# A change to a kernel

A Trainium2 kernel in raw Bass. Each change is traced through the code before it is run; then its result is given, and at the end why.

## The inputs

From the reference program:

~~~python
kernel_name = 'mk_seq_preln_d1_jaxref_r4_9e9750'
~~~

The reference program's inputs, by name, type and shape:

~~~text
L0_attn_X: float32 [2, 2048, 256]
L0_attn_Wq: float32 [256, 256]
L0_attn_Wv: float32 [256, 256]
L0_attn_q_norm_w: float32 [16, 16]
L0_attn_v_norm_w: float32 [16, 16]
L0_ffn_Wg: float32 [256, 32]
L0_ffn_W1: float32 [32, 256, 128]
L0_ffn_W2: float32 [32, 128, 256]
L0_ffn_W3: float32 [32, 256, 128]
L0_ffn_Ws1: float32 [256, 256]
L0_ffn_Ws2: float32 [256, 256]
L0_ffn_Ws3: float32 [256, 256]
~~~

## The kernel

This version passes the check below. Parts that the changes do not touch are left out, as marked.

~~~python
from contextlib import ExitStack
import concourse.bass as bass
from concourse import mybir
F32 = mybir.dt.float32
F16 = mybir.dt.float16
I32 = mybir.dt.int32
U32 = mybir.dt.uint32
ALU = mybir.AluOpType
ACT = mybir.ActivationFunctionType
AX_X = mybir.AxisListType.X
P = 128
LN_EPS = 1e-5
# ... lines 13 to 19 left out
        self.r3 = t % 3
        self.r4 = t % 4
        self.r8 = t % 8
        self.p = t // 2
        self.pb = self.p % 2
def pipelined(n, depth, step):
    for i in range(n + depth):
        def tile_of(skew, more=0):
            return Tile(i - skew) if 0 <= i - skew < n + more else None
# ... lines 29 to 31 left out
def wait(eng, sem, count, most=None):
    if count > 0:
        eng.wait_ge(sem, count if most is None else min(count, most))
def build(nc, X, Wq, Wv, q_norm_w, v_norm_w, Wg, W1, W2, W3, Ws1, Ws2, Ws3, out):
    B, L, D = X.shape
    H, d = q_norm_w.shape
# ... lines 38 to 41 left out
    NT = T // P
    NTB = L // P
    KC = D // P
    FC = FS // P
# ... lines 46 to 51 stand in the diff
    PADS_FROM = 8
    PADS_BY = PADS_FROM + 48
    NE = 3 * (E + 1)
    STR = T + P
    RW = D + E + E
    DST = D + E
    ROWS = T * TOP_K
    NR = 2 * H + 2
    EARLY = 5
    AHEAD1 = 5
    LAG = 3
    HG = P // d
    NP_ = H // 2
    PB = 24
    ZC = 32
# ... lines 67 to 76 stand in the diff
        return P + 2 * (j - NU) + h if mixed(j) else j
    def mixed_among(n):
# ... lines 79 to 89 left out
    ctx = ExitStack()
    with ctx:
        def sb(name, shape, dt=F32):
            return ctx.enter_context(nc.sbuf_tensor(name, shape, dt))
        def pb(name):
            return ctx.enter_context(nc.psum_tensor(name, [P, 512], F32))
        def sem(name):
            return ctx.enter_context(nc.semaphore(name))
# ... lines 98 to 102 left out
        xall = sb("xall", [P, NT, D])
# ... lines 104 to 108 left out
        ident = sb("ident", [P, P])
        tri = sb("tri", [P, P])
        wqc = sb("wqc", [P, KC])
        wvc = sb("wvc", [P, KC])
# ... lines 113 to 116 left out
        head_mask = sb("head_mask", [P, KC, P])
        tri16 = sb("tri16", [P, P], F16)
# ... lines 119 to 132 left out
        mv2, mv1 = mv[:, 0:8], mv[:, 8:8 + NT]
# ... lines 134 to 141 left out
        st2 = sb("st2", [P, 6])
        nb = sb("nb", [P, 2, 2])
        ss = sb("ss", [P, 4, NR])
        rr = sb("rr", [P, 2, NR])
# ... lines 146 to 149 left out
        w_bd = sb("w_bd", [P, 2, KC * P])
# ... lines 151 to 165 left out
        cut = [0]
        def part(width):
# ... lines 168 to 180 stand in the diff
        wq_in = s_sb.rearrange("p j g r l -> p (j g r l)")[:, 0:512].rearrange("p (k c) -> p k c", k=2)
        wv_in = s_sb.rearrange("p j g r l -> p (j g r l)")[:, 512:1024].rearrange("p (k c) -> p k c", k=2)
# ... lines 183 to 186 left out
        xr = xg
# ... lines 188 to 195 left out
        def w13_staged(j):
# ... lines 197 to 233 left out
        blk = sb("blk", [P, 2])
        ejc = sb("ejc", [P, 2])
# ... lines 236 to 256 stand in the diff
        y_out = [sem(f"y_out{b}") for b in range(8)]
        parts_in = [sem(f"parts_in{b}") for b in range(PB)]
# ... lines 259 to 261 left out
        QT = TG // P
        HEAD_CONSTS = 13
# ... lines 264 to 270 stand in the diff
        def _(sp):
            sp.dma_start(xall[:, 0:4, :], x_tiles[:, 0:4, :]).then_inc(S["x_first"], 16)
            sp.dma_start(wq_in, Wq.rearrange("(k p) c -> p k c", p=P)).then_inc(S["w_in"], 16)
            sp.dma_start(wv_in, Wv.rearrange("(k p) c -> p k c", p=P)).then_inc(S["w_in"], 16)
            sp.dma_start(xall[:, 4:8, :], x_tiles[:, 4:8, :]).then_inc(S["x_second"], 16)
            for wc, w in ((wqc, q_norm_w), (wvc, v_norm_w)):
# ... lines 277 to 300 left out
            def store_pad(e):
                sp.reg_load(pad_at[e % 4], pad_i[0:1, e:e + 1])
                at = nc.s_assert_within(sp.snap(pad_at[e % 4]), 0, E * STR, skip_runtime_bounds_check_because="a place of the table")
# ... lines 304 to 307 left out
            for j in range(NJ):
# ... lines 309 to 312 left out
                if mixed(j):
                    for h in range(2):
                        r = block_at[(2 * j + h) % 4]
                        sp.reg_load(r, brow[0:1, column(j, h):column(j, h) + 1])
                        at = nc.s_assert_within(sp.snap(r), 0, E * STR, skip_runtime_bounds_check_because="a half block of the table")
                        sp.dma_start(xg[h * HB:(h + 1) * HB, j % 8, :], xs[bass.ds(at, HB)]).then_inc(loaded[j % 8], 16)
                else:
                    r = block_at[j % 4]
                    sp.reg_load(r, brow[0:1, column(j):column(j) + 1])
                    at = nc.s_assert_within(sp.snap(r), 0, E * STR, skip_runtime_bounds_check_because="a block of the table")
# ... lines 323 to 343 left out
        def _(pool):
            def pool_wait(sem, count):
                wait(pool, sem, count)
            pool.memset(ident[:], 0.0).then_inc(S["ident_done"], 1)
            pool.wait_ge(S["ident_done"], 1)
            pool.affine_select(out=ident[:], in_=ident[:], compare_op=ALU.not_equal, fill=1.0, base=0,
                               pattern=[[-1, P]], channel_multiplier=1).then_inc(S["ident_done"], 1)
            c = [0]
            def chain(ins):
                c[0] += 1
                ins.then_inc(S["consts_pool"], 1)
                pool.wait_ge(S["consts_pool"], c[0])
# ... lines 356 to 368 left out
            chain(pool.affine_select(out=tri[:], in_=tri[:], compare_op=ALU.is_ge, fill=0.0, base=0,
                                     pattern=[[1, P]], channel_multiplier=-1))
            chain(pool.memset(head_mask[:], 1.0))
            for base, mult in ((0, 1), (d - 1, -1)):
                for g in range(KC):
                    v = head_mask[:, g, :].rearrange("p (h e) -> p h e", e=d)
                    chain(pool.affine_select(out=v, in_=v, compare_op=ALU.is_ge, fill=0.0, base=base,
                                             pattern=[[-d * mult, HG], [0, d]], channel_multiplier=mult))
# ... lines 377 to 382 left out
            chain(pool.affine_select(out=tri16[:], in_=tri16[:], compare_op=ALU.is_ge, fill=0.0, base=-1,
                                     pattern=[[1, P]], channel_multiplier=-1))
# ... lines 385 to 388 left out
            def scatter(a, k):
                pool.indirect_dma_start(out=xs, out_offset=bass.IndirectOffsetOnAxis(ap=posi[:, a.r8, k:k + 1], axis=0),
                                        in_=xr[:, a.r8, :], in_offset=None).then_inc(scattered[a.r8], 16)
            def step(tile_of):
                if (a := tile_of(9)) is not None:
                    pool_wait(S["xr_done"], a.t + 1)
                    pool_wait(S["prob_done"], a.p + 1)
                    pool_wait(S["dest_done"], a.t + 1)
                    pool_wait(S["pos_done"], a.p + 1)
# ... lines 398 to 408 stand in the diff
                    scatter(a, 3)
            pipelined(NT, 9, step)
            pool.wait_ge(S["ys_zeroed"], 16 * ZC)
            for j in range(NJ):
                pool.wait_ge(S["y_done"], j + 1)
                wait(pool, S["y2_done"], mixed_among(j + 1))
# ... lines 415 to 421 left out
        def _(act):
            act.preload_act_table_set("natural_log_exp_and_others")
            def normalise(t):
                if t < EARLY:
                    wait(act, S["nb1_done"], (t + 2) // 3 + 1)
                    bias, scale = nb1[:, t:t + 1], rs1[:, t:t + 1]
# ... lines 428 to 447 stand in the diff
                if (a := tile_of(6)) is not None:
                    wait(act, S["x2T_ps"], a.t + 1)
                    wait(act, S["xnT_ps"], a.t + 6, NT)
                    act.copy(x2T_all[:, :, a.t * P:(a.t + 1) * P], pT0[:, 0:D].rearrange("p (g m) -> p g m", g=KC)
                             ).then_inc(S["x2T_done"], 1)
                    if a.t == NT - 2:
                        act.wait_ge(S["ot_ps"], NT)
                        act.dma_start(w2[:], W2.rearrange("e p c -> p e c")).then_inc(S["w2_in"], 16)
                if (a := closing(tile_of(8))) is not None:
                    wait(act, S["nmx_done"], a.p + 1)
# ... lines 458 to 486 stand in the diff
                    wait(act, S["vm_done"], a.p)
                    act.copy(rk[:].rearrange("p h e -> p (h e)"), pT0[:, D:D + 2 * E]).then_inc(S["rk_done"], 1)
                if (a := closing(tile_of(7))) is not None:
# ... lines 490 to 492 left out
                    act.copy(lg[:, a.pb].rearrange("p h e -> p (h e)"), pT0[:, P:P + 2 * E]).then_inc(S["lg_done"], 1)
                if (a := closing(tile_of(6))) is not None:
# ... lines 495 to 502 stand in the diff
                    first = 0 if a.t < NT else 2 * H
                    wait(act, S["ss_done"], a.t + 1, NT)
                    wait(act, S["var2_done"], a.t + 1 - LAG)
                    act.activation(lnm[:, first:NR], ss[:, a.r4, first:NR], ACT.Ln, bias=eps_col[:]).then_inc(S["ln_done"], 1)
                if (a := closing(tile_of(7))) is not None:
                    wait(act, S["max_done"], 2 * a.p + 2)
                    act.activation(nmx[:, a.pb, :], m8[:, :, 0], ACT.Copy, scale=-1.0).then_inc(S["nmx_done"], 1)
                if (a := tile_of(1, LAG)) is not None:
                    first = 0 if a.t < NT else 2 * H
                    wait(act, S["ln_done"], a.t + 1)
                    wait(act, S["rms_done"], a.t)
                    act.activation(guess[:, first:NR], lnm[:, first:NR], ACT.Exp, scale=-0.5).then_inc(S["guess_done"], 1)
                if (a := closing(tile_of(7))) is not None:
                    wait(act, S["nmx_done"], a.p + 1)
# ... lines 517 to 530 stand in the diff
                wait(act, S["h_ps"], FC * g + m + 1)
# ... lines 532 to 621 left out
        def _(pe):
# ... lines 623 to 630 left out
            for k in range(KC):
                for n, w in enumerate((wq_in, wv_in)):
                    for o in range(KC):
                        at = n * D + o * P
# ... lines 635 to 637 left out
            def shared_half(g, m, n):
                for k in range(KC):
                    last = pe.matmul(h_bank(g, m, n)[:], ws13[:, k, n, m * P:(m + 1) * P],
                                     x2T_all[:, k, g * TG:(g + 1) * TG], start=(k == 0), stop=(k == KC - 1))
                if n == 1:
                    last.then_inc(S["h_ps"], 1)
            def shared_h(g, m):
                pe.wait_ge(S["gsh_done"], FC * (g - 1) + m + 1)
                shared_half(g, m, 0)
                shared_half(g, m, 1)
            def shared_z(g):
                pe.wait_ge(S["gsh_done"], FC * (g + 1))
                for q in range(QT):
                    wait(pe, S["z_done"], min(QT * g + q - 1, QT * LATE))
                    wait(pe, S["summed"], QT * (g - LATE) + q - 1)
                    for m in range(FC):
# ... lines 654 to 744 stand in the diff
                if (a := closing(tile_of(5))) is not None:
# ... lines 746 to 753 stand in the diff
                            last = pe.matmul(pT0[32 * j:32 * j + 32, 0:P], wg[:, k, :],
                                             x2T_all[:, k, (a.t - 1 + h) * P:(a.t + h) * P], start=True, stop=True,
                                             skip_group_check=True)
# ... lines 757 to 790 stand in the diff
            pe.matmul(pT0[:, 0:E], ones16[:], mcum[:, 0, 0, :], start=True, stop=True).then_inc(S["cnt_ps"], 1)
            pe.wait_ge(S["x2T_done"], NT)
            pe.wait_ge(S["silu_done"], 1)
            shared_half(1, 1, 1)
            pe.wait_ge(S["silu_done"], 2)
            shared_half(2, 0, 0)
# ... lines 797 to 891 left out
        def _(dve):
            c = [0]
            def chain(ins):
                c[0] += 1
                ins.then_inc(S["consts_dve"], 1)
                dve.wait_ge(S["consts_dve"], c[0])
# ... lines 898 to 948 left out
            dve.wait_ge(S["consts_pool"], HEAD_CONSTS + 1)
            dve.wait_ge(S["wc_in"], 64)
            dve.wait_ge(S["ident_done"], 2)
            halves = ident[:].rearrange("p (h k e) -> p h k e", h=2, k=KC)
            chain(dve.tensor_tensor(pick.rearrange("p (h e) -> p h e", h=2), halves[:, :, 0, :], halves[:, :, 1, :], ALU.add))
            for r in range(2):
# ... lines 955 to 968 stand in the diff
                    wait(dve, S["rank_ps"], a.p)
                    dve.tensor_tensor(mcum[:, 1 - a.pb, 0, :], mcum[:, a.pb, 1, :], mask[:, a.pb, 1, :], ALU.add
                                      ).then_inc(S["mcum_done"], 1)
                if (a := tile_of(5)) is not None:
                    wait(dve, S["rms_done"], a.t + 1 + LAG)
                    wait(dve, S["xr_done"], a.t - 1)
                    wait(dve, S["xn_done"], a.t - 2 + AHEAD1 + 1, NT)
                    if a.t + AHEAD1 < NT:
                        dve.scalar_tensor_tensor(out=nb[:, a.b, :], in0=pair(a.t, 0), scalar=-1.0, in1=rr[:, (a.t + LAG) % 2, 2 * H:NR],
                                                 op0=ALU.mult, op1=ALU.mult).then_inc(S["nb2_done"], 1)
                    else:
                        dve.scalar_tensor_tensor(out=nb[:, a.b, 0:1], in0=mv2[:, a.t % 8, 0:1], scalar=-1.0,
                                                 in1=rr[:, (a.t + LAG) % 2, 2 * H:2 * H + 1], op0=ALU.mult, op1=ALU.mult
# ... lines 982 to 1012 stand in the diff
                if (a := tile_of(4)) is not None:
                    wait(dve, S["mean2"], a.t + 1)
                    wait(dve, S["ln_done"], a.t)
                    if a.t + AHEAD1 < NT:
                        wait(dve, S["mean1"], a.t + AHEAD1 + 1)
                        dve.tensor_scalar(ss[:, (a.t + LAG) % 4, 2 * H:NR], pair(a.t, 1), LN_EPS - RMS_EPS, None, ALU.add
                                          ).then_inc(S["var2_done"], 1)
# ... lines 1020 to 1025 stand in the diff
                    dve.tensor_reduce(ss[:, a.r4, 0:2 * H], sq.rearrange("p (h e) -> p h e", e=d), AX_X, ALU.add
                                      ).then_inc(S["ss_done"], 1)
                if (a := closing(tile_of(7))) is not None:
                    wait(dve, S["lg_done"], a.p + 1)
                    wait(dve, S["nmx_done"], a.p)
                    dve.max(m8[:, 0, :], lg[:, a.pb, 0, :]).then_inc(S["max_done"], 1)
# ... lines 1032 to 1035 left out
                if (a := closing(tile_of(8))) is not None:
                    wait(dve, S["rin_done"], a.p + 1)
                    wait(dve, S["xr_done"], a.t + 1)
                    dve.tensor_tensor(xr[:, a.r8 - 1:a.r8 + 1, D:D + E], ex[:, a.pb], rin[:].unsqueeze(2).to_broadcast([P, 2, E]),
                                      ALU.mult).then_inc(S["prob_done"], 1)
                if (a := closing(tile_of(7))) is not None:
                    wait(dve, S["lg_done"], a.p + 1)
                    wait(dve, S["nmx_done"], a.p)
                    dve.max(m8[:, 1, :], lg[:, a.pb, 1, :]).then_inc(S["max_done"], 1)
# ... lines 1045 to 1059 stand in the diff
                    wait(dve, S["max_done"], 2 * a.p + 2)
                    dve.tensor_copy(v8[:, :, 0:TOP_K], m8[:, :, 0:TOP_K]).then_inc(S["v8_done"], 1)
                if (a := tile_of(1, LAG)) is not None:
                    cols = slice(0 if a.t < NT else 2 * H, NR)
                    wait(dve, S["guess_done"], a.t + 1)
                    dve.scalar_tensor_tensor(out=newt[:, 0, cols], in0=ss[:, a.r4, cols], scalar=RMS_EPS, in1=guess[:, cols],
# ... lines 1066 to 1096 left out
                if (a := closing(tile_of(8))) is not None:
                    wait(dve, S["mask_done"], a.p + 1)
                    dve.tensor_tensor_scan(xr[:, a.r8, DST:DST + E], ones_f[:, 0:E], mask[:, a.pb, 1, :],
                                           dst_f[:, a.t:a.t + 1], ALU.mult, ALU.add).then_inc(S["dest_done"], 1)
                if (a := closing(tile_of(7))) is not None:
                    wait(dve, S["repl_done"], 2 * a.p + 2)
                    wait(dve, S["rank_ps"], a.p - 1)
                    dve.tensor_tensor(mask[:, a.pb], lgr[:], lg[:, a.pb], ALU.not_equal).then_inc(S["mask_done"], 1)
# ... lines 1105 to 1119 stand in the diff
                wait(dve, S["z_ps"], QT * (g - 1))
                dve.tensor_tensor(gsh[:, g % 2, m, :], sg[:, m, :], h_bank(g, m, 1)[:], ALU.mult).then_inc(S["gsh_done"], 1)
# ... lines 1122 to 1137 left out
                dve.tensor_tensor(xall[:, t, :], xall[:, t, :], parts_bank(t)[:, 0:D], ALU.add).then_inc(S["half_sum"], 1)
                wait(dve, S["half_sum"], t + 1)
                dve.tensor_tensor(xall[:, t, :], xall[:, t, :], parts_bank(t)[:, D:2 * D], ALU.add).then_inc(S["added"], 1)
# ... lines 1141 to 1217 left out
                    dve.tensor_copy(geT[:, a.b, :], (pT1, pO)[a.b][:, 0:P]).then_inc(S["gT_done"], 1)
# ... lines 1219 to 1221 left out
                        dve.tensor_tensor(sg[:, 0, :], sg[:, 0, :], h_bank(NPRE, 0, 1)[:], ALU.mult).then_inc(S["kept"], 1)
# ... lines 1223 to 1327 left out
~~~

## The check

Each version is built for the chip and then run in the instruction-level simulator with its race detector on. The run must end, and the outputs must be finite and agree with the reference within bounds. A version can fail by a data race, a semaphore race, a deadlock, NaN or inf, wrong values, a read of memory that it has not written, or a refusal by the build. The simulator fills memory that was never written with NaN and refuses most reads of bytes that still belong to an earlier tile.

## Change 1, to the kernel above

~~~diff
--- before.py
+++ after.py
@@ -46,6 +46,7 @@
     PAIRS = T * TOP_K
     CAP = CAP_FACTOR * PAIRS // E
     HB = P // 2
+    CH = P // 2
     NM = E // 2
     NU = PAIRS // P
     NJ = NU + NM
@@ -67,10 +68,10 @@
     TG = 512
     NG = T // TG
     assert D == 256 and d == 16 and F == 128 and FS == 256 and E == 32
-    def banks_copied(t):
-        return t
-    def banks_masked(t):
-        return 3 * t
+    def scores_masked(t):
+        return 2 * t
+    def states_summed(t, c=0):
+        return 2 * t + c
     def mixed(j):
         return j >= NU
     def column(j, h=0):
@@ -168,13 +169,13 @@
             cut[0] += width
             assert cut[0] <= E * D
             return arena[:, cut[0] - width:cut[0]]
-        s_sb = part(2048).rearrange("p (j g r l) -> p j g r l", j=4, g=2, r=2)
+        s_sb = part(1024).rearrange("p (j g r l) -> p j g r l", j=4, g=2, r=2)
         sq = part(512)
         qm = part(512).rearrange("p (r g l) -> p r g l", r=2, g=2)
         qn = part(512).rearrange("p (b c) -> p b c", b=2)
         qT = part(512).rearrange("p (b g l) -> p b g l", b=2, g=2)
         vp = part(2 * NP_ * 3 * d).rearrange("p (b n k e) -> p b n k e", b=2, n=NP_, k=3)
-        xn = part(3 * 256).rearrange("p (b c) -> p b c", b=3)
+        xn = part(4 * 256).rearrange("p (b c) -> p b c", b=4)
         xnT = part(3 * 256).rearrange("p (b g m) -> p b g m", b=3, g=2)
         oT = part(256).rearrange("p (g l) -> p g l", g=2)
         wqv = part(KC * 512).rearrange("p (k c) -> p k c", k=KC)
@@ -236,21 +237,27 @@
         erow = head_mask[0:1].rearrange("p g c -> p (g c)").bitcast(I32)
         brow = w_bd[0:1, 0, :].bitcast(I32)
         pT0, pT1, pQV, pO = pb("pT0"), pb("pT1"), pb("pQV"), pb("pO")
-        pS = [pb(f"pS{j}") for j in range(4)]
-        early = {(1, 0, 0): pQV, (1, 0, 1): pO, (1, 1, 0): pT1, (1, 1, 1): pS[0], (2, 0, 0): pS[2], (2, 0, 1): pS[1],
-                 (2, 1, 0): pS[3], (2, 1, 1): pT1, (3, 0, 0): pS[2], (3, 0, 1): pS[3],
+        pS_all = ctx.enter_context(nc.psum_tensor("pS", [P, 4, 512], F32))
+        pS = [pS_all[:, j, :] for j in range(4)]
+        pQT, pOT = pS_all[:, 1, 256:512], pS_all[:, 0, 256:512]
+        pO_chunks = pS_all[:, 2:4, 256:256 + KC * CH].rearrange("p c (g l) -> p c g l", g=KC)
+        early = {(0, 0, 0): pS[1], (0, 0, 1): pS[3], (0, 1, 0): pS[2], (0, 1, 1): pS[0],
+                 (1, 0, 0): pQV, (1, 0, 1): pO, (1, 1, 0): pT1, (1, 1, 1): pS[1], (2, 0, 0): pS[2], (2, 0, 1): pS[3],
+                 (2, 1, 0): pS[0], (2, 1, 1): pT1, (3, 0, 0): pS[2], (3, 0, 1): pS[3],
                  (3, 1, 0): pT0, (3, 1, 1): pQV}
+        def carry(b, c):
+            return w_bd[:, b, c * P:(c + 1) * P].rearrange("p (g j e) -> p g j e", g=KC, j=2)
         def h_bank(g, m, n):
             return early.get((g, m, n), pS[2 * m + n])
         names = """x_first x_second x_third x_rest w_in wc_in wg_in ident_done consts_pool consts_dve zeros_dve wt_ps wt_done
             stats1 mean1 var1_done rstd1 nb1_done xn_done xnT_ps xnT_done qv_ps sq_done ss_done ln_done guess_done newta newtb rms_done
-            qn_done v_done qT_ps qm_done qT_done state_ps state_done scores_ps masked o1_ps o_ps oT_done
+            qn_done v_done qT_ps qm_done qT_done state_ps carried scores_ps masked o1_ps o_ps oT_done
             ot_ps x2_done stats2 mean2 var2_done nb2_done xr_done x2T_ps x2T_done lgT_ps lgT_done logits_ps
             lg_done max_done nmx_done v8_done repl_done exp_done rin_done prob_done mask_done
             mcum_done rank_ps rk_done vm_done p8_done pos_done dest_done ys_zeroed
             w13_in w2_in ws_in h_ps silu_done gsh_done z_ps z_done
             cnt_ps tabs pads_known spare_stored tab_blk row_ps erow_done brow_done
-            xT_ps xT_done hb_ps sge_done ge_done gT_ps gT_done y_ps y_done parts_sum parts_copied half_sum added summed s_copied masked_pool padded w13_staged w2_staged y2_done kept""".split()
+            xT_ps xT_done hb_ps sge_done ge_done gT_ps gT_done y_ps y_done parts_sum parts_copied half_sum added summed padded w13_staged w2_staged y2_done kept""".split()
         S = {n: sem(n) for n in names}
         scattered = [sem(f"scattered{b}") for b in range(8)]
         loaded = [sem(f"loaded{b}") for b in range(8)]
@@ -264,7 +271,7 @@
         ROOTS = [(0, 1), (1, 3), (4, EARLY - 4)]
         LATE = NG - 2
         POOL_CONSTS = 19
-        DVE_CONSTS = 20
+        DVE_CONSTS = 22
         NP2 = NT // 2
         block = ctx.enter_context(nc.Block())
         @block.sync
@@ -398,11 +405,6 @@
                     scatter(a, 0)
                 if (a := tile_of(9)) is not None:
                     scatter(a, 1)
-                if (a := tile_of(2)) is not None:
-                    pool_wait(S["s_copied"], banks_copied(a.t) + 1)
-                    v = s_sb[:, 1].rearrange("p g r l -> p (g r) l")
-                    pool.affine_select(out=v, in_=v, compare_op=ALU.is_ge, fill=0.0, base=0,
-                                       pattern=[[0, 4], [1, P]], channel_multiplier=-1).then_inc(S["masked_pool"], 1)
                 if (a := tile_of(9)) is not None:
                     scatter(a, 2)
                 if (a := tile_of(9)) is not None:
@@ -428,20 +430,16 @@
                 else:
                     wait(act, S["nb2_done"], t - AHEAD1 + 1)
                     bias, scale = nb[:, (t - AHEAD1) % 2, 1:2], rr[:, (t - AHEAD1 + LAG) % 2, NR - 1:NR]
-                wait(act, S["state_ps"], t - 2)
-                act.activation(xn[:, t % 3, :], xall[:, t, :], ACT.Identity, bias=bias, scale=scale).then_inc(S["xn_done"], 1)
+                wait(act, S["state_ps"], states_summed(t - 3))
+                act.activation(xn[:, t % 4, :], xall[:, t, :], ACT.Identity, bias=bias, scale=scale).then_inc(S["xn_done"], 1)
             normalise(0)
             for k in range(KC):
                 act.wait_ge(S["wt_ps"], k + 1)
                 act.copy(wqv[:, k, :], (pT0, pT1)[k][:]).then_inc(S["wt_done"], 1)
-            def copy_scores(a, j):
-                wait(act, S["scores_ps"], 4 * a.t + j + 1)
-                wait(act, S["o_ps"], a.t)
-                act.copy(s_sb[:, j].rearrange("p g r l -> p (g r l)"), pS[j][:]).then_inc(S["s_copied"], 1)
             def step(tile_of):
                 if (a := tile_of(1)) is not None:
                     wait(act, S["xnT_ps"], a.t + 1)
-                    wait(act, S["scores_ps"], 4 * (a.t - 2))
+                    wait(act, S["scores_ps"], a.t - 2)
                     act.copy(xnT[:, a.r3], pT0[:, D:2 * D].rearrange("p (g m) -> p g m", g=KC)).then_inc(S["xnT_done"], 1)
                     if a.t == 0:
                         normalise(1)
@@ -458,29 +456,29 @@
                     wait(act, S["prob_done"], a.p - 1)
                     act.activation(ex[:, a.pb, 1, :], lg[:, a.pb, 1, :], ACT.Exp, bias=nmx[:, a.pb, 1:2], scale=1.0,
                                    accum_out=se[:, a.pb, 1:2]).then_inc(S["exp_done"], 1)
-                if (a := tile_of(3)) is not None:
-                    copy_scores(a, 1)
+                if (a := tile_of(0)) is not None and a.t > 1:
+                    normalise(a.t)
+                if (a := tile_of(5)) is not None:
+                    wait(act, S["nb2_done"], a.t + 1)
+                    wait(act, scattered[a.r8], 64 * (a.t // 8))
+                    act.activation(xr[:, a.r8, 0:D], xall[:, a.t, :], ACT.Identity, bias=nb[:, a.b, 0:1],
+                                   scale=rr[:, (a.t + LAG) % 2, 2 * H:2 * H + 1]).then_inc(S["xr_done"], 1)
                 if (a := tile_of(2)) is not None:
                     wait(act, S["qT_ps"], a.t + 1)
-                    wait(act, S["scores_ps"], 4 * a.t)
+                    wait(act, S["scores_ps"], a.t)
                     for r in range(2):
                         for g in range(KC):
-                            last = act.activation(qm[:, r, g, :], pT0[:, g * P:(g + 1) * P], ACT.Copy,
+                            last = act.activation(qm[:, r, g, :], pQT[:, g * P:(g + 1) * P], ACT.Copy,
                                                   scale=mwq[:, r, g:g + 1])
                     last.then_inc(S["qm_done"], 1)
                 if (a := tile_of(2)) is not None:
                     wait(act, S["qT_ps"], a.t + 1)
                     wait(act, S["o1_ps"], a.t - 1)
-                    act.copy(qT[:, a.b], pT0[:, 0:D].rearrange("p (g m) -> p g m", g=KC)).then_inc(S["qT_done"], 1)
-                if (a := tile_of(5)) is not None:
-                    wait(act, S["nb2_done"], a.t + 1)
-                    wait(act, scattered[a.r8], 64 * (a.t // 8))
-                    act.activation(xr[:, a.r8, 0:D], xall[:, a.t, :], ACT.Identity, bias=nb[:, a.b, 0:1],
-                                   scale=rr[:, (a.t + LAG) % 2, 2 * H:2 * H + 1]).then_inc(S["xr_done"], 1)
+                    act.copy(qT[:, a.b], pQT.rearrange("p (g m) -> p g m", g=KC)).then_inc(S["qT_done"], 1)
                 if (a := tile_of(1)) is not None:
                     wait(act, S["qv_ps"], a.t + 1)
                     wait(act, S["ss_done"], a.t)
-                    act.activation(sq, pQV[:], ACT.Square, scale=float(d) ** -0.5).then_inc(S["sq_done"], 1)
+                    act.activation(sq, (pQV, pO)[a.b][:], ACT.Square, scale=float(d) ** -0.5).then_inc(S["sq_done"], 1)
                 if (a := closing(tile_of(8))) is not None:
                     wait(act, S["rank_ps"], a.p + 1)
                     wait(act, S["lgT_ps"], a.p + 2, NP2)
@@ -495,8 +493,15 @@
                     wait(act, S["lgT_ps"], a.p + 1)
                     wait(act, S["logits_ps"], a.p)
                     act.copy(lgT[:], pT0[:, 0:P]).then_inc(S["lgT_done"], 1)
-                if (a := tile_of(0)) is not None and a.t > 1:
-                    normalise(a.t)
+                if (a := tile_of(3)) is not None:
+                    wait(act, S["o_ps"], a.t + 1)
+                    wait(act, S["ot_ps"], a.t)
+                    if a.t == 0:
+                        act.wait_ge(S["wc_in"], 64)
+                    for g in range(KC):
+                        last = act.activation(oT[:, g, :].rearrange("p (c l) -> p c l", c=2), pO_chunks[:, :, g, :], ACT.Copy,
+                                              scale=wvc[:, g:g + 1])
+                    last.then_inc(S["oT_done"], 1)
                 if (a := tile_of(1, LAG)) is not None:
                     if a.t == 0:
                         act.wait_ge(S["consts_dve"], DVE_CONSTS)
@@ -517,14 +522,6 @@
                     wait(act, S["prob_done"], a.p - 1)
                     act.activation(ex[:, a.pb, 0, :], lg[:, a.pb, 0, :], ACT.Exp, bias=nmx[:, a.pb, 0:1], scale=1.0,
                                    accum_out=se[:, a.pb, 0:1]).then_inc(S["exp_done"], 1)
-                if (a := tile_of(3)) is not None:
-                    wait(act, S["o_ps"], a.t + 1)
-                    wait(act, S["ot_ps"], a.t)
-                    if a.t == 0:
-                        act.wait_ge(S["wc_in"], 64)
-                    for g in range(KC):
-                        last = act.activation(oT[:, g, :], pO[:, g * P:(g + 1) * P], ACT.Copy, scale=wvc[:, g:g + 1])
-                    last.then_inc(S["oT_done"], 1)
             pipelined(NT, 8, step)
             act.preload_act_table(ACT.Silu)
             def half_silu(g, m):
@@ -654,91 +651,98 @@
                         last = pe.matmul((pQV, pO)[q % 2][:, 0:D], gsh[:, g % 2, m, q * P:(q + 1) * P], ws2[:, m, :],
                                          start=(m == 0), stop=(m == FC - 1))
                     last.then_inc(S["z_ps"], 1)
+            def add_to_state(a, c):
+                wait(pe, S["v_done"], a.t + 1)
+                wait(pe, S["carried"], states_summed(a.t, c))
+                for g in range(KC):
+                    for j in range(4):
+                        last = pe.matmul(pT1[32 * j:32 * j + 32, g * 2 * d:(g + 1) * 2 * d],
+                                         xn[c * CH:(c + 1) * CH, a.r4, g * P + 32 * j:g * P + 32 * j + 32],
+                                         vp[c * CH:(c + 1) * CH, a.b, 4 * g + j, 0:3:2, :],
+                                         start=(a.t % NTB == 0 and c == 0 and g == 0), stop=True, skip_group_check=True)
+                last.then_inc(S["state_ps"], 1)
             def step(tile_of):
                 if (a := tile_of(5)) is not None:
                     if a.t == NT - 3:
-                        pe.wait_ge(S["masked"], banks_masked(NT))
-                        pe.wait_ge(S["s_copied"], banks_copied(NT))
+                        pe.wait_ge(S["masked"], scores_masked(NT))
                         shared_half(0, 0, 0)
                     wait(pe, S["xr_done"], a.t + 1)
-                    wait(pe, S["qT_done"], a.t + 4, NT)
-                    wait(pe, S["qm_done"], a.t + 4, NT)
                     wait(pe, S["lg_done"], (a.t - 1) // 2)
                     wait(pe, S["rk_done"], (a.t - 2) // 2)
                     wait(pe, S["lgT_done"], a.t // 2)
+                    wait(pe, S["x2T_done"], a.t)
+                    wait(pe, S["xnT_done"], a.t + 5, NT)
                     for c in range(KC):
                         last = pe.transpose(pT0[:, c * P:(c + 1) * P], xr[:, a.r8, c * P:(c + 1) * P], ident[:])
                     last.then_inc(S["x2T_ps"], 1)
                     if a.t == NT - 2:
                         shared_half(0, 1, 0)
                     if a.t == NT - 1:
+                        pe.wait_ge(S["x2_done"], NT)
                         shared_half(0, 1, 1)
                 if (a := tile_of(0)) is not None:
                     wait(pe, S["xn_done"], a.t + 1)
-                    wait(pe, S["qT_done"], a.t - 1)
-                    wait(pe, S["qm_done"], a.t - 1)
+                    wait(pe, S["xnT_done"], a.t)
+                    wait(pe, S["x2T_done"], a.t - 5)
                     for g in range(KC):
-                        last = pe.transpose(pT0[:, D + g * P:D + (g + 1) * P], xn[:, a.r3, g * P:(g + 1) * P], ident[:])
+                        last = pe.transpose(pT0[:, D + g * P:D + (g + 1) * P], xn[:, a.r4, g * P:(g + 1) * P], ident[:])
                     last.then_inc(S["xnT_ps"], 1)
                 if (a := tile_of(2)) is not None:
                     if a.t == 0:
                         pe.wait_ge(S["consts_dve"], DVE_CONSTS)
                     wait(pe, S["qm_done"], a.t + 1)
-                    wait(pe, S["masked"], banks_masked(a.t))
-                    wait(pe, S["s_copied"], banks_copied(a.t))
+                    wait(pe, S["qT_done"], a.t + 1)
+                    wait(pe, S["oT_done"], a.t)
+                    wait(pe, S["x2_done"], a.t - 1)
                     for g in range(KC):
-                        for j in range(4):
-                            last = pe.matmul(pS[j][:, g * 256:(g + 1) * 256], xnT[32 * j:32 * j + 32, a.r3, g, :],
-                                             qm[32 * j:32 * j + 32, :, g, :], start=(g == 0), stop=True,
-                                             skip_group_check=True)
-                            if g == KC - 1:
-                                last.then_inc(S["scores_ps"], 1)
-                if (a := tile_of(3)) is not None:
-                    wait(pe, S["oT_done"], a.t + 1)
-                    for g in range(KC):
-                        last = pe.transpose(pO[:, D + g * P:D + (g + 1) * P], oT[:, g, :], ident[:])
-                    last.then_inc(S["ot_ps"], 1)
-                    if a.t == NT - 2:
-                        pe.wait_ge(S["state_done"], NT - 1)
-                        shared_half(1, 1, 0)
-                    if a.t == NT - 1:
-                        shared_half(0, 0, 1)
+                        for c in range(2):
+                            for j in range(4):
+                                last = pe.matmul(pS[j][c * CH:(c + 1) * CH, g * P:(g + 1) * P],
+                                                 xnT[32 * j:32 * j + 32, a.r3, g, c * CH:(c + 1) * CH],
+                                                 qm[32 * j:32 * j + 32, :, g, c * CH:(c + 1) * CH],
+                                                 start=(g == 0), stop=True, skip_group_check=True)
+                    last.then_inc(S["scores_ps"], 1)
+                if (a := tile_of(0)) is not None:
+                    wait(pe, S["xnT_done"], a.t + 1)
+                    wait(pe, S["qn_done"], a.t - 1)
+                    wait(pe, S["v_done"], a.t - 1)
+                    pe.matmul((pQV, pO)[a.b][:], xnT[:, a.r3, 0, :], wqv[:, 0, :], start=True, stop=False)
                 if (a := tile_of(1)) is not None:
                     if a.t == 0:
                         keep_busy(2, 512)
                     wait(pe, S["qn_done"], a.t + 1)
-                    wait(pe, S["x2T_done"], a.t - 3)
-                    wait(pe, S["xnT_done"], a.t + 2, NT)
+                    wait(pe, S["masked"], scores_masked(a.t - 1) + 1)
                     for g in range(KC):
-                        last = pe.transpose(pT0[:, g * P:(g + 1) * P], qn[:, a.b, g * P:(g + 1) * P], ident[:])
+                        last = pe.transpose(pQT[:, g * P:(g + 1) * P], qn[:, a.b, g * P:(g + 1) * P], ident[:])
                     last.then_inc(S["qT_ps"], 1)
                     if a.t == NT - 1:
                         pe.wait_ge(S["ws_in"], 48)
-                        pe.wait_ge(S["v_done"], NT)
+                        pe.wait_ge(S["v_done"], NT - 1)
                         shared_half(1, 0, 0)
                 if (a := tile_of(0)) is not None:
-                    wait(pe, S["xnT_done"], a.t + 1)
-                    wait(pe, S["qn_done"], a.t)
-                    wait(pe, S["v_done"], a.t)
-                    for k in range(KC):
-                        last = pe.matmul(pQV[:], xnT[:, a.r3, k, :], wqv[:, k, :], start=(k == 0), stop=(k == KC - 1))
-                    last.then_inc(S["qv_ps"], 1)
+                    pe.matmul((pQV, pO)[a.b][:], xnT[:, a.r3, 1, :], wqv[:, 1, :], start=False, stop=True).then_inc(S["qv_ps"], 1)
+                if (a := tile_of(3)) is not None:
+                    wait(pe, S["oT_done"], a.t + 1)
+                    wait(pe, S["masked"], scores_masked(a.t + 1) + 1, scores_masked(NT))
+                    for g in range(KC):
+                        last = pe.transpose(pOT[:, g * P:(g + 1) * P], oT[:, g, :], ident[:])
+                    last.then_inc(S["ot_ps"], 1)
+                    if a.t == NT - 1:
+                        shared_half(0, 0, 1)
                 if (a := closing(tile_of(6))) is not None:
                     if a.t == NT - 1:
-                        pe.wait_ge(S["x2_done"], NT)
+                        pe.wait_ge(S["v_done"], NT)
                         shared_half(1, 0, 1)
                     wait(pe, S["lgT_done"], a.p + 1)
                     wait(pe, S["x2T_done"], a.t + 2, NT)
-                    wait(pe, S["qT_done"], a.t + 6, NT)
-                    wait(pe, S["qm_done"], a.t + 6, NT)
+                    wait(pe, S["xnT_done"], a.t + 7, NT)
                     pe.matmul(pT0[:, P:P + 2 * E], lgT[:], pick, start=True, stop=True).then_inc(S["logits_ps"], 1)
                 if (a := closing(tile_of(7))) is not None:
                     wait(pe, S["mask_done"], a.p + 1)
                     wait(pe, S["mcum_done"], 2 * a.p + 1)
                     wait(pe, S["lg_done"], a.p + 1)
                     wait(pe, S["x2T_done"], a.t + 3, NT)
-                    wait(pe, S["qT_done"], a.t + 7, NT)
-                    wait(pe, S["qm_done"], a.t + 7, NT)
+                    wait(pe, S["xnT_done"], a.t + 8, NT)
                     pe.matmul(pT0[:, D:D + 2 * E], tri16[:], mask[:, a.pb].rearrange("p h e -> p (h e)"), start=True, stop=False)
                     pe.matmul(pT0[:, D:D + 2 * E], ones16[:], mcum[:, a.pb].rearrange("p h e -> p (h e)"), start=False, stop=True
                               ).then_inc(S["rank_ps"], 1)
@@ -746,8 +750,7 @@
                     if a.t == 1:
                         pe.wait_ge(S["wg_in"], 16)
                     wait(pe, S["x2T_done"], a.t + 1)
-                    wait(pe, S["qT_done"], a.t + 5, NT)
-                    wait(pe, S["qm_done"], a.t + 5, NT)
+                    wait(pe, S["xnT_done"], a.t + 6, NT)
                     for h in range(2):
                         for k in range(KC):
                             j = KC * h + k
@@ -757,34 +760,35 @@
                     last.then_inc(S["lgT_ps"], 1)
                 if (a := tile_of(2)) is not None:
                     wait(pe, S["qT_done"], a.t + 1)
-                    wait(pe, S["state_done"], a.t)
-                    wait(pe, S["x2_done"], a.t)
+                    wait(pe, S["carried"], states_summed(a.t, 1))
+                    wait(pe, S["masked"], scores_masked(a.t + 1))
                     for g in range(KC):
-                        for j in range(4):
-                            at = g * P + 32 * j
-                            last = pe.matmul(pO[32 * j:32 * j + 32, g * P:(g + 1) * P], w_bd[:, a.b, at:at + 32], qT[:, a.b, g, :],
-                                             start=(g == 0), stop=False, skip_group_check=True)
+                        for turn in range(2):
+                            for j in range(4):
+                                i = j // 2
+                                c = (i + turn) % 2
+                                last = pe.matmul(pO_chunks[32 * j:32 * j + 32, c, g, :], carry(a.b, c)[i * CH:(i + 1) * CH, g, j % 2, :],
+                                                 qT[i * CH:(i + 1) * CH, a.b, g, c * CH:(c + 1) * CH],
+                                                 start=(g == 0), stop=False, skip_group_check=True)
                     last.then_inc(S["o1_ps"], 1)
                 if (a := tile_of(2)) is not None and a.t < NT - 1:
-                    wait(pe, S["v_done"], a.t + 1)
-                    wait(pe, S["state_done"], a.t)
-                    for g in range(KC):
-                        for j in range(4):
-                            last = pe.matmul(pT1[32 * j:32 * j + 32, g * 2 * d:(g + 1) * 2 * d],
-                                             xn[:, a.r3, g * P + 32 * j:g * P + 32 * j + 32], vp[:, a.b, 4 * g + j, 0:3:2, :],
-                                             start=(a.t % NTB == 0 and g == 0), stop=True, skip_group_check=True)
-                    last.then_inc(S["state_ps"], 1)
+                    add_to_state(a, 1)
                 if (a := tile_of(2)) is not None:
-                    wait(pe, S["v_done"], a.t + 1)
-                    wait(pe, S["masked"], banks_masked(a.t + 1))
-                    wait(pe, S["masked_pool"], banks_copied(a.t + 1))
+                    pe.wait_ge(S["o1_ps"], a.t + 1)
                     for g in range(KC):
                         for r in range(2):
-                            for j in range(4):
-                                last = pe.matmul(pO[32 * j:32 * j + 32, g * P:(g + 1) * P],
-                                                 vp[:, a.b, 4 * g + j, r:r + 2, :], s_sb[:, j, g, r, :],
-                                                 start=False, stop=(r == 1), skip_group_check=True)
+                            for c in range(2):
+                                for j in range(4):
+                                    last = pe.matmul(pO_chunks[32 * j:32 * j + 32, c, g, :],
+                                                     vp[c * CH:(c + 1) * CH, a.b, 4 * g + j, r:r + 2, :],
+                                                     s_sb[c * CH:(c + 1) * CH, j, g, r, :],
+                                                     start=False, stop=(r == 1), skip_group_check=True)
                     last.then_inc(S["o_ps"], 1)
+                if (a := tile_of(1)) is not None:
+                    add_to_state(a, 0)
+                if (a := tile_of(2)) is not None and a.t == NT - 1:
+                    pe.wait_ge(S["carried"], states_summed(NT - 1, 1))
+                    shared_half(1, 1, 0)
             pipelined(NT, 7, step)
             pe.wait_ge(S["mcum_done"], NT)
             pe.wait_ge(S["rk_done"], NP2)
@@ -955,14 +959,31 @@
                 chain(dve.tensor_scalar(mwq[:, r, :], wqc[:], par_f[:, r:r + 1], None, ALU.mult))
             for g in range(KC):
                 chain(dve.tensor_scalar(head_mask[:, g, :], head_mask[:, g, :], wqc[:, g:g + 1], None, ALU.mult))
+            chain(dve.tensor_copy(head_mask[CH:P, :, 0:CH], head_mask[CH:P, :, CH:P]))
+            chain(dve.tensor_copy(tri[CH:P, 0:CH], tri[CH:P, CH:P]))
             chain(dve.tensor_copy(padrow[:, DST:DST + E], pdst_i[:]))
             assert c[0] == DVE_CONSTS
             bias1(2)
-            def mask_scores(a, j):
-                wait(dve, S["scores_ps"], 4 * a.t + j + 1)
+            def mask_scores(a, half):
+                banks = slice(2 * half, 2 * half + 2)
+                wait(dve, S["scores_ps"], a.t + 1)
                 wait(dve, S["o_ps"], a.t)
-                dve.tensor_tensor(s_sb[:, j].rearrange("p g r l -> p (g r) l"), pS[j][:].rearrange("p (n l) -> p n l", l=P),
-                                  tri[:].unsqueeze(1).to_broadcast([P, 4, P]), ALU.mult).then_inc(S["masked"], 1)
+                dve.tensor_tensor(s_sb[:, banks].rearrange("p j g r l -> p j (g r) l"),
+                                  pS_all[:, banks, 0:4 * CH].rearrange("p j (n l) -> p j n l", l=CH),
+                                  tri[:, 0:CH].unsqueeze(1).unsqueeze(1).to_broadcast([P, 2, 4, CH]), ALU.mult).then_inc(S["masked"], 1)
+            def carry_state(t, c):
+                if c == 0:
+                    wait(dve, S["state_ps"], states_summed(t))
+                    wait(dve, S["o1_ps"], t - 1)
+                else:
+                    wait(dve, S["state_ps"], states_summed(t, 1))
+                    wait(dve, S["o1_ps"], t - 1)
+                if c == 0 and t % NTB == 0:
+                    dve.memset(carry(t % 2, 0), 0.0).then_inc(S["carried"], 1)
+                else:
+                    dve.tensor_tensor(carry(t % 2, c),
+                                      pT1[:, 0:KC * 2 * d].rearrange("p (g e) -> p g e", g=KC).unsqueeze(2).to_broadcast([P, KC, 2, 2 * d]),
+                                      head_mask[:, :, 0:CH].rearrange("p g (j e) -> p g j e", j=2), ALU.mult).then_inc(S["carried"], 1)
             def step(tile_of):
                 if (a := closing(tile_of(9))) is not None:
                     wait(dve, S["mcum_done"], 2 * a.p + 1)
@@ -982,31 +1003,38 @@
                                                  ).then_inc(S["nb2_done"], 1)
                 if (a := tile_of(3)) is not None:
                     mask_scores(a, 0)
-                if (a := tile_of(4)) is not None:
-                    wait(dve, S["ot_ps"], a.t + 1)
-                    dve.tensor_tensor(xall[:, a.t, :], xall[:, a.t, :], pO[:, D:2 * D], ALU.add).then_inc(S["x2_done"], 1)
+                if (a := tile_of(2)) is not None:
+                    wait(dve, S["rms_done"], a.t + 1)
+                    wait(dve, S["o_ps"], a.t - 1)
+                    wait(dve, S["state_ps"], states_summed(a.t - 1))
+                    dve.tensor_tensor(vp[:, a.b, :, 0:3:2, :], (pQV, pO)[a.b][:, D:2 * D].rearrange("p (n r e) -> p n r e", r=2, e=d),
+                                      rr[:, a.b, H:2 * H].rearrange("p (n r) -> p n r", r=2).unsqueeze(3).to_broadcast([P, NP_, 2, d]),
+                                      ALU.mult).then_inc(S["v_done"], 1)
+                if (a := tile_of(3)) is not None:
+                    carry_state(a.t, 1)
+                if (a := tile_of(3)) is not None:
+                    mask_scores(a, 1)
                 if (a := closing(tile_of(8))) is not None:
                     wait(dve, S["mask_done"], a.p + 1)
                     wait(dve, S["mcum_done"], 2 * a.p)
                     wait(dve, S["rank_ps"], a.p - 1)
                     dve.tensor_tensor(mcum[:, a.pb, 1, :], mcum[:, a.pb, 0, :], mask[:, a.pb, 0, :], ALU.add
                                       ).then_inc(S["mcum_done"], 1)
-                if (a := tile_of(3)) is not None:
-                    mask_scores(a, 3)
-                if (a := tile_of(4)) is not None:
-                    wait(dve, S["x2_done"], a.t + 1)
-                    dve.bn_stats(st2[:], xall[:, a.t, :]).then_inc(S["stats2"], 1)
-                if (a := tile_of(3)) is not None:
-                    mask_scores(a, 2)
-                if (a := tile_of(4)) is not None:
-                    wait(dve, S["stats2"], a.t + 1)
-                    dve.bn_aggr(mv2[:, a.t % 8, :], st2[:]).then_inc(S["mean2"], 1)
                 if (n := tile_of(-6)) is not None:
                     if n.t == 8:
                         dve.wait_ge(S["x_third"], 16)
                     if n.t == 16:
                         dve.wait_ge(S["x_rest"], 16)
                     stats1(n.t)
+                if (a := tile_of(4)) is not None:
+                    wait(dve, S["ot_ps"], a.t + 1)
+                    dve.tensor_tensor(xall[:, a.t, :], xall[:, a.t, :], pOT, ALU.add).then_inc(S["x2_done"], 1)
+                if (a := tile_of(4)) is not None:
+                    wait(dve, S["x2_done"], a.t + 1)
+                    dve.bn_stats(st2[:], xall[:, a.t, :]).then_inc(S["stats2"], 1)
+                if (a := tile_of(4)) is not None:
+                    wait(dve, S["stats2"], a.t + 1)
+                    dve.bn_aggr(mv2[:, a.t % 8, :], st2[:]).then_inc(S["mean2"], 1)
                 if (a := closing(tile_of(8))) is not None:
                     wait(dve, S["exp_done"], 2 * a.p + 2)
                     dve.reciprocal(rin[:], se[:, a.pb, :]).then_inc(S["rin_done"], 1)
@@ -1020,6 +1048,8 @@
                     else:
                         dve.tensor_scalar(ss[:, (a.t + LAG) % 4, 2 * H:2 * H + 1], mv2[:, a.t % 8, 1:2], LN_EPS - RMS_EPS, None, ALU.add
                                           ).then_inc(S["var2_done"], 1)
+                if (a := tile_of(3)) is not None and a.t < NT - 1:
+                    carry_state(a.t + 1, 0)
                 if (a := tile_of(1)) is not None:
                     wait(dve, S["sq_done"], a.t + 1)
                     wait(dve, S["ln_done"], a.t - 3)
@@ -1045,15 +1075,6 @@
                 if (a := closing(tile_of(8))) is not None:
                     wait(dve, S["vm_done"], a.p + 1)
                     dve.max(p8[:, 0, :], vm[:, 0, :]).then_inc(S["p8_done"], 1)
-                if (a := tile_of(3)) is not None and a.t < NT - 1:
-                    wait(dve, S["state_ps"], a.t + 1)
-                    wait(dve, S["o1_ps"], a.t)
-                    if (a.t + 1) % NTB == 0:
-                        dve.memset(w_bd[:, 1 - a.b, :], 0.0).then_inc(S["state_done"], 1)
-                    else:
-                        dve.tensor_tensor(w_bd[:, 1 - a.b, :].rearrange("p (g j c) -> p g j c", g=KC, j=4),
-                                          pT1[:, 0:KC * 2 * d].rearrange("p (g c) -> p g c", g=KC).unsqueeze(2).to_broadcast([P, KC, 4, 2 * d]),
-                                          head_mask[:].rearrange("p g (j c) -> p g j c", j=4), ALU.mult).then_inc(S["state_done"], 1)
                 if (n := tile_of(-6)) is not None:
                     mean1(n.t)
                 if (a := closing(tile_of(7))) is not None:
@@ -1105,15 +1126,8 @@
                 if (a := tile_of(1)) is not None:
                     wait(dve, S["rms_done"], a.t + 1)
                     wait(dve, S["qT_ps"], a.t - 1)
-                    dve.tensor_tensor(qn[:, a.b, :].rearrange("p (h e) -> p h e", e=d), pQV[:, 0:D].rearrange("p (h e) -> p h e", e=d),
+                    dve.tensor_tensor(qn[:, a.b, :].rearrange("p (h e) -> p h e", e=d), (pQV, pO)[a.b][:, 0:D].rearrange("p (h e) -> p h e", e=d),
                                       rr[:, a.b, 0:H].unsqueeze(2).to_broadcast([P, H, d]), ALU.mult).then_inc(S["qn_done"], 1)
-                if (a := tile_of(1)) is not None:
-                    wait(dve, S["rms_done"], a.t + 1)
-                    wait(dve, S["o_ps"], a.t - 1)
-                    wait(dve, S["state_ps"], a.t - 1)
-                    dve.tensor_tensor(vp[:, a.b, :, 0:3:2, :], pQV[:, D:2 * D].rearrange("p (n r e) -> p n r e", r=2, e=d),
-                                      rr[:, a.b, H:2 * H].rearrange("p (n r) -> p n r", r=2).unsqueeze(3).to_broadcast([P, NP_, 2, d]),
-                                      ALU.mult).then_inc(S["v_done"], 1)
             pipelined(NT, 9, step)
             def half_gate(g, m):
                 wait(dve, S["silu_done"], FC * g + m + 1)
~~~

### Trace

1. Hunks in order.
- `CH = P // 2`; `scores_masked`, `states_summed` replace the old counters.
- Arena: `s_sb` 2048 to 1024, `xn` three slots to four.
- PSUM: four `pS` banks become `pS_all`; `pQT` in bank 1, `pOT` in bank 0, `pO_chunks` in banks 2 and 3; `early` remapped; `carry` views of `w_bd`; semaphore `carried` added, `s_copied`, `masked_pool` and `state_done` removed.
- `DVE_CONSTS` 22.
- Pool: the masking block goes.
- Act: `normalise` waits and moves; `copy_scores` goes; `qm`, `qT`, `sq`, `oT` read new banks.
- PE: `add_to_state`, chunked scores, o1, o2, the QV product split in two, new waits, moved shared halves.
- DVE: two constants, `mask_scores` over two banks, `carry_state`, `v` moved to skew 2, `x2` from `pOT`.

2. Shapes. `part(1024)` as j=4, g=2, r=2 gives l=64. `wq_in` and `wv_in` use columns 0:512 and 512:1024, exactly the part. The arena shrinks by 1024 and grows by 256. PSUM is 4+4=8 banks. Scores write 64 partitions by 128 columns (K=32, M=64, N=2*64). The mask covers [P,2,4,64]. `pO_chunks` has 2*64 columns from 256. `carry` is 2*2*32=128 columns. All counts agree.

3. Constants. Does the chunk mask hold for rows 64:128? `tri[CH:P, 0:CH]` receives `tri[CH:P, CH:P]`, the triangle of the second half; `head_mask` likewise, after the weight multiplication. Both are chained, one input each, and `tri` precedes `head_mask` in Pool's chain. 20+2=22 matches. Later readers of `tri`, if any, are left out.

4. State counts. PE order is (0,0),(0,1),(1,0)..., so `state_ps` is 2t+c+1 after (t,c). DVE emits carry(0,1) as 1, carry(1,0) as 2, hence carry(t,c) brings `carried` to 2t+c. `add_to_state` waits `states_summed(a.t, c)` = 2t+c, so pT1 has been read before it grows. `carry_state` waits 2t+c of `state_ps`, exactly the additions before it. o1 waits 2t+1. For tile 0, carry(0,0) is never emitted; the old o1 for tile 0 also read all of `w_bd[:, 0]` with no counted state, so its initial contents come from left-out lines covering the same bytes. At a sequence start the memset is count 2t, and the next `start` at (t,0) waits for it.

5. Slots. `xn[t % 4]` waits 2(t-3), so tile t-4 is summed twice; at t=4 that is 2. `vp` waits `o_ps` t-1 and `state_ps` 2(t-1), covering t-2. `carry` slots wait `o1_ps` t-1. `rr[t%2]` is now read at DVE iteration t+2, one before tile t+2's root step at skew 1. The `xnT` slot waits scores t-2, which covers t-3.

6. Accumulation bits. The Trainium skill's PSUM page says a first matmul clears the whole bank for the quadrants written. Does a start break an open sum? In o1, each (bank 2+c, quadrant j) starts once at g=0; g=1 overwrites clear bits; between o1 and o2 only pT1 is touched. pQV/pO stays open between k=0 and k=1: the step between writes pQT (bank 1), and `shared_half(1, 0, 0)` only occurs at i=NT, when no QV product exists. `keep_busy(2, 512)` at i=1 also lies between, with tile 1's sum open in pO; its target bank is in left-out lines, so this remains unproved.

7. Row tiles. The PSUM page warns that different row tiles writing one bank and quadrant at once collide. In o1, i=j//2 fixes the row tile per quadrant; turn 0 puts i=0 in bank 2 and i=1 in bank 3, turn 1 swaps them in other quadrants. o2 uses row tile c in bank 2+c on all quadrants, which would meet o1's row tile 1 in bank 2 quadrants 2 and 3; `pe.wait_ge(S["o1_ps"], a.t + 1)` stands between. Scores use row tile j in bank j. State chunks are separated by `carried`.

8. Engine conflicts in shared banks.
- Bank 1: `qT` transposes for t wait masked 2(t-1)+1, banks 0 and 1 of tile t-1 read. Scores of t wait `qm_done` and `qT_done` t+1.
- Bank 0: `ot` for t waits masked 2(t+1)+1; scores of t wait `x2_done` t-1, tile t-2's read at PE iteration t+2.
- Banks 2, 3: o1 waits masked 2(t+1); scores wait `oT_done` t.
- pQV/pO: QV of t waits `qn_done` and `v_done` t-1, so tile t-2 is finished, and its square came before.
- pT0: at i, x2T waits `x2T_done` i-5 and `xnT_done` i; logits, rank and lgT wait `xnT_done` i+1 and `x2T_done` i-4. Removed `qT_done` waits belonged to a tenant now gone.

9. Deadlock, middle trip i. PE: scores(i-2) need Act qm of iteration i, which needs qT(i-2) from PE i-1. qT(i-1) needs qn(i-1), DVE i, then mask(i-2,0), early in DVE i+1, whose scores are issued already. ot(i-3) needs Act oT of i, fed by o2(i-3). o1(i-2) needs carry(i-2,1) and mask(i-2,1), DVE i+1, preceded by v(i-1) and state(i-2,0) from PE i-1. state(i-1,0) needs carry(i-1,0) in DVE i+1, which follows x2(i-3) (ot already issued), `rin` (exp early in Act i+1, fed by xnT(i)) and state(i-2,1), issued earlier. No cycle. On the first trip, state(0,0) at PE 1 needs v(0), DVE 2, with no carry due.

10. Tail. i=NT+2: `masked` 2NT frees pS[1] for (0,0,0); after `oT_done` NT, (0,0,1) takes pS[3]. i=NT+3: (0,1,0) in pS[2]. i=NT+4: `x2_done` NT frees pS[0]. (1,0,0) in pQV waits `v_done` NT-1: the last tile is in pO. (1,0,1) waits NT. (1,1,0) in pT1 waits `carried` 2NT-1, equal to the last carry(NT-1,1); state additions total 2NT-1 and the last was issued at i=NT. Then (1,1,1) in pS[1] follows silu 1, and (2,0,0) in pS[2] follows silu 2, the readers of (0,0,0) and (0,1,0).

11. Later groups. (2,0,1) in pS[3] and (2,1,0) in pS[0] take the banks of (0,0,1) and (0,1,1), the same owners as under the old map. For a `shared_h(3, 0)` the wait is 5, which covers gate (2,0) and frees pS[2] and pS[3]. A `shared_h` for group 4 in the default banks would wait 7 and 8, covering the earlier shared halves there.

12. Forecast: a pass is most likely. The riskiest new access is o2 onto banks just written by o1 from the other row tile, closed by the `o1_ps` wait; the residue is the unseen bank of `keep_busy` and the unseen initial fill of `w_bd`.

Verdict before the run: it passes the check (chance of passing: 77 in 100).

### Result

The version failed with a data race.

~~~text
RaceCondition: Single-core race (core 0)
READ(tri16) without proper synchronization with prior op WRITE(tri16) which is Pool instruction #29, but this READ is only synchronized with Pool instructions through #27.
Prior Instruction I-1963 :  PL TensorScalarAffineSelect wait:S[consts_pool]>=15 out=[dt.float16@tri16_set:[[128, 128], [1, 128]]] in=[R[Pool_zero], dt.float16@tri16_set:[[128, 128], [1, 128]]] base=-1 pattern=[[1, 128]] channel_multiplier=-1 compare_op=AluOpType.is_ge fill_value=nan  update:S[consts_pool]++1
Current Instruction I-9187 :  PE Matmult wait:S[xnT_done]>=9 out=[dt.float32@pT0_set+256:[[512, 128], [1, 64]]] in=[dt.float16@mask_set:[[128, 128], [1, 64]], dt.float16@tri16_set:[[128, 128], [1, 128]]] start_tensor_calc=True stop_tensor_calc=False tile_size=(128, 128) tile_position=(0, 0) 
~~~

## Trying a fix

The message names the first rank matmul, which reads `tri16` while PE is ordered behind Pool only through #27. `tri16`'s `affine_select` is Pool #29; it waits `consts_pool` 15, so it raises the count to 16. DVE's printed wait is `HEAD_CONSTS + 1` = 14, so it cannot pass on 16. Formerly PE's o2 waited `masked_pool`, raised by Pool after these constants; removing Pool's masking and that wait cut the edge. The deletion is intended, so PE needs a direct wait for the constants. `POOL_CONSTS` likely counts all of them, any later ones included. Placing it in o2 of tile 0, the old wait's place, precedes every rank matmul and lets `o_ps` carry the order to Act and DVE as before.

~~~diff
--- before.py
+++ after.py
@@ -775,4 +775,6 @@
                     add_to_state(a, 1)
                 if (a := tile_of(2)) is not None:
+                    if a.t == 0:
+                        pe.wait_ge(S["consts_pool"], POOL_CONSTS)
                     pe.wait_ge(S["o1_ps"], a.t + 1)
                     for g in range(KC):
~~~

Count 19 comes after count 16, so `tri16` is complete before tile 0's o2 and before any rank matmul; other constants up to 19 are covered too. A stall would need Pool's count to stop below 19 or a later constant to depend on PE, both unlikely since the old `masked_pool` wait also stood behind Pool's constants. No space changes. The main risk is a second fault hidden behind this one, in the later trips or the tail. Chance of passing: 74 in 100.

The patched version failed with a data race.

~~~text
PsumBankConflict: PSUM bank conflict (core 0): PE WRITE(pS) and the earlier DVE READ(pS) both use PSUM bank 4, partitions 0-31, and nothing orders them: the earlier instruction is DVE instruction #777 and engine PE is only synchronized with DVE instructions through #776. Two engines may not access one 2048-byte PSUM bank within the same 32-partition quadrant at the same time, reads included and whether or not their bytes overlap (here partitions 0-127 on DVE and 0-127 on PE): the bank is one single-ported RAM per partition and the hardware does not arbitrate. On trn2 the NEFF runs to completion and NRT reports TRAINIUM_NC_ERROR_TYPE_PSUM_COLLISION (NRT_EXEC_COMPLETED_WITH_ERR, code 1004), a colliding read can return corrupted data and a colliding Activation or DVE write is mostly dropped; measured for every pairing of a PE write, an Activation read or write and a DVE read or write in one block, clean across quadrants and across banks. Order the two with a semaphore wait, or put them on different banks. (neuron-cc's scheduler fences such pairs, in a pass concourse does not run; Tile s
~~~

### A second try, on top of the first

The run shows the `tri16` fault gone; another one that it hid now shows. The message, cut at its end, puts a PE write on bank 4, which is `pS[0]` after `pT0`, `pT1`, `pQV` and `pO`; DVE reads it in #777 and PE is ordered through #776. The ot transposes write `pOT` there and x2 reads it. Normally ot(t) waits `masked` 2(t+1)+1, raised a DVE iteration after x2(t-1). At t = NT-1 the cap leaves 2*NT, raised by the second mask of iteration NT+2, while x2(NT-2) comes later in that same iteration. So #776 is that mask and #777 most likely x2. Step 8 overlooks the cap. The repair waits `x2_done` a.t at ot; the other printed writers of bank 0 already have their own waits.

~~~diff
--- before.py
+++ after.py
@@ -725,4 +725,5 @@
                     wait(pe, S["oT_done"], a.t + 1)
                     wait(pe, S["masked"], scores_masked(a.t + 1) + 1, scores_masked(NT))
+                    wait(pe, S["x2_done"], a.t)
                     for g in range(KC):
                         last = pe.transpose(pOT[:, g * P:(g + 1) * P], oT[:, g, :], ident[:])
~~~

For t = NT-1 the wait is `x2_done` NT-1, raised by x2(NT-2), whose own ot was issued one PE iteration earlier, so no cycle arises. For smaller t the `masked` wait already implies it. Scores wait `x2_done` t-1 and `shared_half(0, 1, 1)` waits NT, so bank 0 is then closed. The remaining risk lies after the pipeline, where the left-out readers of the remapped banks and any further lost order behind `masked_pool` or `s_copied` could show. Chance of passing: 77 in 100.

The patched version passed the check.

The passing run confirms both added orders together; neither hunk was passed alone, and the patched version was not run on a chip. It cures both faults and keeps the change. The first wait holds o2 of tile 0 until `consts_pool` reaches 19, six PE iterations before the first rank product. For `tri16` alone the wait could stand at that product. That `POOL_CONSTS` counts all of Pool's constants was inferred, since the lines that would show it are left out; `tri16` itself needs only count 16.

## Why change 1 failed

Engines are ordered only by semaphores, as the Trainium skill's architecture page says, and a wait also covers what its raiser finished earlier: `masked_pool` protected the constants by standing behind Pool's `chain`. For the second fault, its PSUM page forbids two engines on one bank and quadrant at once, and a capped wait proves only what its cap proves. On a chip both orders were equally missing.

The trace in hindsight. Of the removed waits, step 8 takes up only those on `qT_done`; no step followed the removed `masked_pool` wait. Step 1 lists it as removed, yet nothing later asks what else it ordered. Step 3 counts `DVE_CONSTS` and checks `tri`, and does not ask how Pool's later constants reach their readers. The printed `HEAD_CONSTS = 13`, `POOL_CONSTS = 19` and the rank product's wait list would have raised that question.

Step 8 is also false on ot: it gives the wait as "masked 2(t+1)+1" and omits the cap `scores_masked(NT)`. Its statement holds up to t = NT-2 and fails at NT-1, which step 10 on the tail does not take up either. The second run reported that race, and the patched version closes it with `x2_done`.

The forecast in step 12 named o2 after o1 as the riskiest access, and its residue was `keep_busy` and the fill of `w_bd`; no run reported a fault at any of these.

To carry over. When a change removes a wait, list the earlier accesses of the raising engine which that wait also covered, and for each one that a later access still conflicts with, such as the write of `tri16`, find another order between the two. Evaluate a capped wait at every tile where the cap binds, here the last one.
